# A change to a kernel

A Trainium2 kernel in raw Bass. Each change is traced through the code before it is run; then its result is given, and at the end why.

## The inputs

From the reference program:

~~~python
kernel_name = 'mk_prb_d1_jaxref_r4_e43d69'
_drawn_inputs = setup_inputs
def setup_inputs(seed: int=0):
    np.random.seed(seed)
    _w = jnp.asarray
    def _L0_attn_setup():
        import jax, jax.numpy as jnp
        import numpy as np
        import math
        D_MODEL = 256
        NUM_HEADS = 16
        D_HEAD = D_MODEL // NUM_HEADS
        N_FREQ = D_HEAD // 2 + 1
        COMPRESSION_RATIO = 0.5
        def _spectral_filter(t, mask):
            tf = jnp.fft.rfft(t, axis=-1)
            tf = tf * mask
            return jnp.fft.irfft(tf, n=t.shape[-1], axis=-1).astype(t.dtype)
        key = jax.random.key(seed)
        k_x, k_qkv, k_out, k_b, k_m = jax.random.split(key, 5)
        B, S = (2, 512)
        x = jax.random.normal(k_x, (B, S, D_MODEL), dtype=jnp.float32)
        w_qkv = jax.random.normal(k_qkv, (D_MODEL, 3 * D_MODEL), dtype=jnp.float32) / math.sqrt(D_MODEL)
        w_out = jax.random.normal(k_out, (D_MODEL, D_MODEL), dtype=jnp.float32) / math.sqrt(D_MODEL)
        b_out = jax.random.normal(k_b, (D_MODEL,), dtype=jnp.float32) * 0.01
        init_logit = math.log(COMPRESSION_RATIO / (1.0 - COMPRESSION_RATIO))
        mask_logits = init_logit + 0.1 * jax.random.normal(k_m, (N_FREQ,), dtype=jnp.float32)
        return {'x': x, 'w_qkv': w_qkv, 'w_out': w_out, 'b_out': b_out, 'mask_logits': mask_logits}
    _L0_attn_in = _L0_attn_setup()
    def _L0_ffn_setup():
        import jax, jax.numpy as jnp
        import numpy as np
        import math
        BETA = 0.9
        THRESHOLD = 1.0
        NUM_STEPS = 5
        ALPHA = 2.0
        @jax.custom_vjp
        def spike_fn(u):
            return (u > 0).astype(u.dtype)
        def _spike_fwd(u):
            return (spike_fn(u), u)
        def _spike_bwd(u, g):
            s = jnp.pi / 2.0 * ALPHA * u
            return (g * (ALPHA / 2.0) / (1.0 + s * s),)
        spike_fn.defvjp(_spike_fwd, _spike_bwd)
        key = jax.random.key(seed)
        k1, k2, k3 = jax.random.split(key, 3)
        n_embd = 256
        x = jax.random.normal(k1, (4, 512, n_embd), dtype=jnp.float32)
        W_fc = jax.random.normal(k2, (4 * n_embd, n_embd), dtype=jnp.float32) / math.sqrt(n_embd)
        W_proj = jax.random.normal(k3, (n_embd, 4 * n_embd), dtype=jnp.float32) / math.sqrt(4 * n_embd)
        return {'x': x, 'W_fc': W_fc, 'W_proj': W_proj}
    _L0_ffn_in = _L0_ffn_setup()
    _d = {'L0_attn_x': _L0_attn_in['x'], 'L0_attn_w_qkv': _L0_attn_in['w_qkv'], 'L0_attn_w_out': _L0_attn_in['w_out'], 'L0_attn_b_out': _L0_attn_in['b_out'], 'L0_attn_mask_logits': _L0_attn_in['mask_logits'], 'L0_ffn_W_fc': _L0_ffn_in['W_fc'], 'L0_ffn_W_proj': _L0_ffn_in['W_proj']}
    _x0 = _d['L0_attn_x']
    _d['L0_attn_x'] = jax.random.normal(jax.random.fold_in(jax.random.key(seed), 1), (2, 2048, 256), dtype=_x0.dtype)
    del _x0
    return _d
def setup_inputs(seed=0):
    import zlib
    import numpy as np
    out = dict(_drawn_inputs(seed))
    spreads = {}
    factors = {'L0_attn_b_out': 7.009, 'L0_attn_mask_logits': 35.705}
    for name, (base, spread) in spreads.items():
        noise = np.random.default_rng([zlib.crc32(name.encode()), seed]).standard_normal(out[name].shape)
        drawn = base * np.exp(spread * noise) if base else spread * noise
        out[name] = jnp.asarray(drawn.astype(out[name].dtype))
    for name, factor in factors.items():
        out[name] = (out[name] * factor).astype(out[name].dtype)
    return out
~~~

## The kernel

This version passes the check below. Parts that the changes do not touch are left out, as marked.

~~~python
from contextlib import ExitStack
import numpy as np
import concourse.bass as bass
from concourse import mybir
P = 128
B, S, D = 2, 2048, 256
H, DH = 16, 16
F = 4 * D
NF = DH // 2 + 1
TOK = B * S
KC = D // P
NT = TOK // P
TB = S // P
BLK = 512
NB = TOK // BLK
KT = BLK // P
QB = 2 * H * DH // P
FC = F // P
HALF = S // 2
UNITS = 2 * TB
STEPS = 2 * TB
LEAD = 8
FIRST_MAX = 2 * (UNITS - LEAD)
ALONE = STEPS * (B * H - 1) + LEAD
LAG = 2
PRESETS = 7
WARM = 10
FIRST = 6
PS = 4
QK_BANKS = 2
USES = 3
KEYS = 4 * 16
QUERIES = 4 * 16
SHIFT = 8 * 16
SIDE = 4 * DH
SPIKES = 5
AFTER_COPY = (2, 10, 26)
END_EARLY = [t for t in range(NB) if t % 4 < 3]
END_LATE = [t for t in range(NB) if t % 4 == 3]
END_ORDER = END_EARLY + END_LATE
END_PIECES = (slice(0, 2), slice(2, 3), slice(3, 4))
BETA = 0.9
EPS = 1e-5
SCALE = float(DH) ** -0.5
F32 = mybir.dt.float32
F32R = mybir.dt.float32r
BF16 = mybir.dt.bfloat16
ALU = mybir.AluOpType
ACT = mybir.ActivationFunctionType
AX = mybir.AxisListType.X
def build(nc, x, wqk, wv, wout, bout, logits, wfc, wproj, dft, eye, out):
    with ExitStack() as ctx:
        def sb(name, shape, dt=F32):
            return ctx.enter_context(nc.sbuf_tensor(name, shape, dt))
        def sem(name):
            return ctx.enter_context(nc.semaphore(name))
        qk_dram = nc.dram_tensor("qk_scratch", [2, H, DH, 2, TOK], F32, kind="Internal").ap()
        xnT = sb("xnT", [P, KC, TOK])
        v_all = sb("v_all", [P, NT, D])
        attnT = sb("attnT", [P, KC, TOK])
        counts = sb("counts", [P, NT, D], BF16)
        qst = [sb(f"qst{i}", [P, S], F32R) for i in range(2)]
        kst = [sb(f"kst{i}", [P, S], F32R) for i in range(2)]
        shift_rows = sb("shift_rows", [P, S], F32R)
        ones = sb("ones", [P, P], F32R)
        probs = sb("probs", [P, PS, HALF])
        vst = [sb(f"vst{i}", [P, TB, 32]) for i in range(2)]
        wfc_sb = sb("wfc_sb", [P, KC, F])
        wproj_sb = sb("wproj_sb", [P, FC, D])
        wout_sb = sb("wout_sb", [P, KC, D])
        bout_sb = sb("bout_sb", [P, D])
        ident = sb("ident", [P, P])
        relu_sb = sb("relu_sb", [P, FC, P])
        hid_sb = sb("hid_sb", [P, FC, P])
        y_sb = sb("y_sb", [P, D])
        lif = sb("lif", [P, 7, D])
        o_sb = sb("o_sb", [P, 2, TB // 2, 32])
        o_scaled = sb("o_scaled", [P, TB // 2, 32])
        o_turned = [sb(f"o_turned{i}", [P, D]) for i in range(2)]
        pmax = sb("pmax", [P, TB, 4])
        half_sb = sb("half_sb", [P, BLK])
        nmax = sb("nmax", [P, 8])
        shift = sb("shift", [P, 32])
        shiftT = sb("shiftT", [P, 32])
        rden = sb("rden", [P, TB // 2])
        stats = sb("stats", [P, KT, 6])
        meanvar = sb("meanvar", [P, KT, 2])
        rstd = sb("rstd", [P, 5, KT])
        carrier = sb("carrier", [P, 2])
        filt = sb("filt", [P, 4])
        x_in = attnT[:, 0, 0:2 * KT * D].rearrange("p (b k d) -> p b k d", b=2, k=KT)
        x_norm = attnT[:, 0, 2 * KT * D:4 * KT * D].rearrange("p (b k d) -> p b k d", b=2, k=KT)
        xb = probs[:, 0:2, :].rearrange("p b (c t) -> p b c t", c=KC)
        hilo = [[t.rearrange("p (c t) -> p c t", c=2) for t in
                 (probs[:, 2, :], probs[:, 3, :], relu_sb[:, :, :].rearrange("p f t -> p (f t)"),
                  hid_sb[:, :, :].rearrange("p f t -> p (f t)"))],
                [attnT[:, 1, w * HALF:(w + 1) * HALF].rearrange("p (c t) -> p c t", c=2) for w in range(QB)]]
        early = counts[:, :, :].bitcast(F32).rearrange("p a b -> p (a b)")
        dft_sb, gated_sb, filter_sb = (early[:, k * P:(k + 1) * P] for k in range(3))
# ... lines 100 to 108 left out
        ring = ctx.enter_context(nc.psum_tensor("ring", [P, 3, HALF], F32))
        banks = ctx.enter_context(nc.psum_tensor("banks", [P, 2, BLK], F32))
        po, misc = banks[:, 0, :], banks[:, 1, :]
        even_slot, max_slot, odd_slot = (ring[:, k, :] for k in range(3))
        def first_part(n):
            if n < 2 * TB:
                return n % TB // 2, n // TB * 2 + n % 2
            return TB // 2 + (n - 2 * TB) // 2, n % 2
        def late_copy(g):
            return FIRST < g < ALONE and g % STEPS in AFTER_COPY
        places = {}
        for g in range(0, STEPS * B * H, 2):
# ... lines 121 to 129 left out
        def copies_until(g):
            return sum(late_copy(k) for k in range(0, g + 1, 2))
        def score_slot(g):
            return ring[:, places[g - g % 2][1 + g % 2], :]
        def unit_slot(g):
            return ring[:, places[g - g % 2][0], :]
        def unit_of(s):
            turn, at = divmod((s - LEAD) % UNITS, TB)
            return turn * TB // 2 + at % (TB // 2), at // (TB // 2)
        mx = max_slot.rearrange("p (c e) -> p c e", c=2)
        proj_end = [ring[:, k, :].rearrange("p (k d) -> p k d", k=KT) for k in range(3)]
# ... lines 141 to 174 left out
        half_taken = sem("half_taken")
        half_max = sem("half_max")
# ... lines 177 to 180 left out
        max_step = sem("max_step")
# ... lines 182 to 209 left out
        def use(i, k):
            return USES * i + 2 + k
        DOWN, UP_A, UP_B = range(USES)
        def end_place(t, k):
            return proj_end[(t + (t == NB - 1 and k == KT - 1)) % 3]
        def qk_psum(t, w):
            return mx[:, w - QK_BANKS, :] if t < 5 and w >= QK_BANKS else banks[:, w % QK_BANKS, :]
        block = ctx.enter_context(nc.Block())
        @block.sync
        def _(sp):
# ... lines 220 to 225 left out
            def store_block(t):
                for w in range(QB):
                    g = w % 2
                    sp.wait_ge(lo_done, QB * t + w + 1 + QK_BANKS)
                    for part in range(2):
                        dst = qk_dram[w // 2, g * 8:(g + 1) * 8, :, part, t * BLK:(t + 1) * BLK].rearrange("h d t -> (h d) t")
                        sp.dma_start(dst, hilo[t % 2][w][:, part, :]).then_inc(stored[w][t % 2], 16)
            def load_keys(h, b, piece):
                cols, tok = (slice(at + piece * HALF, at + (piece + 1) * HALF) for at in (0, b * S))
                keys = qk_dram[1, h, :, :, tok].rearrange("d r t -> (d r) t")
                for group in range(4):
                    sp.dma_start(kst[b][group * 2 * DH:(group + 1) * 2 * DH, cols].bitcast(F32),
                                 keys).then_inc(keys_in[b][piece], 16)
            def load_queries(h, b, piece):
                cols, tok = (slice(at + piece * HALF, at + (piece + 1) * HALF) for at in (0, b * S))
                for side in range(2):
                    for part in range(2):
                        r = side * SIDE + part * 2 * DH
                        queries = qk_dram[0, h, :, part:part + 1, tok].broadcast_to([DH, 2, HALF])
                        sp.dma_start(qst[b][r:r + 2 * DH, cols].bitcast(F32), queries).then_inc(queries_in[b][piece], 16)
            def store_shift(n, half):
                sp.wait_ge(shift_turned, n + 1)
                cols = slice(half * HALF, (half + 1) * HALF)
                for side in range(2):
                    dst = shift_rows[side * SIDE:side * SIDE + 2, cols].rearrange("r (t j q) -> r t j q", j=4, q=32)
                    for j in range(4):
                        sp.dma_start(dst[:, :, j, :].bitcast(F32), shiftT[32 * j:32 * j + 16, :]).then_inc(shift_in, 16)
            def move_output(i, half):
                n, h, b = 2 * i + half, i // 2, i % 2
                sp.wait_ge(out_turned, n + 1)
                row, col = h * DH % P, b * S + half * HALF
                dst = attnT[row:row + DH, h * DH // P, col:col + HALF].rearrange("e (t j q) -> e t j q", j=4, q=32)
                for j in range(4):
                    src = o_turned[half][32 * j:32 * j + DH, :].rearrange("e (t q) -> e t q", q=32)
                    sp.dma_start(dst[:, :, j, :], src).then_inc(out_moved[b][half], 16)
            def wait_stored(times):
                for w in range(QB):
                    for k in range(2):
                        sp.wait_ge(stored[w][k], 32 * times)
# ... lines 265 to 280 left out
            def head(h, b, last=False):
                i = 2 * h + b
                if i and not last:
                    sp.wait_ge(exp_done, STEPS * i + 2)
                    load_keys(h + b, 1 - b, 1)
                store_shift(2 * i + 1, 1)
                if i:
                    move_output(i - 1, 1)
                if i and not last:
                    load_queries(h + b, 1 - b, 1)
                if h < H - 1:
                    sp.wait_ge(exp_done, STEPS * i + TB + 2)
                    load_queries(h + 1, b, 0)
                if last:
                    sp.wait_ge(misc_full, use(i - 1, UP_B) + 1)
                    for t in END_LATE:
                        sp.dma_start(ends[t], x_blocks[t]).then_inc(end_x[t], 16)
                if not last:
                    store_shift(2 * i + 2, 0)
                move_output(i, 0)
                if h < H - 1:
                    sp.wait_ge(exp_done, STEPS * i + TB + TB // 2 + 2)
                    load_keys(h + 1, b, 0)
# ... lines 304 to 320 left out
        def _(pool):
# ... lines 322 to 345 left out
            def stage_v(h, b, after):
                pool.wait_ge(pv_done, after)
                pool.tensor_copy(vst[b][:, :, 0:DH],
                                 v_all[:, b * TB:(b + 1) * TB, bass.ds(h * DH, DH)]).then_inc(vst_ready, 1)
# ... lines 350 to 352 left out
            LIF_LINKS = 4 * (SPIKES - 1) + 2
            def square(tile, part, k):
                c = slice(part * FC // 2, (part + 1) * FC // 2)
                pool.wait_ge(misc_taken, use(tile - 1, k) + 1)
                pool.tensor_tensor(hid_sb[:, c], relu_sb[:, c], relu_sb[:, c], ALU.mult).then_inc(squared, 1)
            square(0, 0, UP_A)
            def head(h, b, last=False):
                i = 2 * h + b
                if not last:
                    stage_v(h + b, 1 - b, STEPS * i + PS)
                square(i, 1, UP_B)
                n = LIF_LINKS * i
                pool.wait_ge(misc_taken, use(i, DOWN) + 1)
                pool.tensor_tensor(acc, zeros, zeros, ALU.add)
                pool.tensor_scalar(spks[0], y_sb[:], 1.0, None, ALU.is_gt)
                pool.tensor_scalar(decayed, y_sb[:], BETA, None, ALU.mult).then_inc(lif_step, 1)
                for step in range(1, SPIKES):
                    pool.wait_ge(lif_step, n + 1)
                    pool.tensor_tensor(upd, decayed, y_sb[:], ALU.add).then_inc(lif_step, 1)
                    pool.wait_ge(lif_step, n + 2)
                    pool.tensor_tensor(mem, upd, spks[(step + 1) % 2], ALU.subtract).then_inc(lif_step, 1)
                    pool.wait_ge(lif_step, n + 3)
                    pool.tensor_tensor(acc, acc, spks[(step + 1) % 2], ALU.add).then_inc(lif_step, 1)
                    pool.tensor_scalar(spks[step % 2], mem, 1.0, None, ALU.is_gt)
                    pool.tensor_scalar(decayed, mem, BETA, None, ALU.mult).then_inc(lif_step, 1)
                    n += 4
                pool.wait_ge(lif_step, n + 1)
                pool.tensor_tensor(acc, acc, spks[(SPIKES - 1) % 2], ALU.add).then_inc(lif_step, 1)
                pool.wait_ge(lif_step, n + 2)
                pool.tensor_tensor(carrier[:, 1:2], zeros[:, 0:1], zeros[:, 0:1], ALU.add)
                pool.tensor_copy(counts[:, bass.ds(i, 1), :].rearrange("p a d -> p (a d)"), acc).then_inc(lif_done, 1)
                if not last:
                    square(i + 1, 0, UP_A)
            for h in range(H - 1):
# ... lines 387 to 391 left out
        def _(act):
# ... lines 393 to 396 left out
            def deviation(t):
                act.wait_ge(var_ready, t + 1)
                act.activation(rstd[:, 1, :], rstd[:, 0, :], ACT.Sqrt).then_inc(std_ready, 1)
            def take_transposed(t, p):
                act.wait_ge(tr_done, t + 1 + 2)
                act.wait_ge(xnt_copied, t + 1)
                act.activation(xb[:, p], even_slot.rearrange("p (c e) -> p c e", c=KC),
                               ACT.Copy).then_inc(xb_ready, 1)
            def load_x(t):
                act.wait_ge(ln_done, t - 1)
                act.dma_start(x_in[:, t % 2], x_blocks[t]).then_inc(x_landed[t % 2], 16)
            def take_high(t, w):
                act.wait_ge(qk_ready, QB * t + w + 1)
                if t > 1:
                    act.wait_ge(stored[w][t % 2], 32 * (t // 2))
                act.activation(hilo[t % 2][w][:, 0, :].bitcast(F32R), qk_psum(t, w), ACT.Copy).then_inc(hi_ready, 1)
            def take_v(t):
                act.wait_ge(v_ready, t + 1)
                act.activation(v_all[:, bass.ds(t * KT, KT), :], odd_slot.rearrange("p (k d) -> p k d", k=KT),
                               ACT.Copy).then_inc(v_taken, 1)
# ... lines 417 to 428 left out
                        load_x(t + 3)
                    if t == 4 and w == 1:
                        deviation(6)
                if t < NB - 1:
                    take_transposed(t + 1, (t + 1) % 2)
                if t < 4:
                    deviation(t + 2)
                if t == 4:
                    deviation(7)
                    act.activation(filt[:, 1:2], filt[:, 0:1], ACT.Exp)
                take_v(t)
            def exponentials(g, s):
                act.wait_ge(score_ready, g + 1)
                act.wait_ge(pv_done, g + 1)
                act.activation(probs[:, s % PS, :], score_slot(g), ACT.Exp, scale=SCALE).then_inc(exp_done, 1)
            def take_half(p):
                act.wait_ge(half_ready, p + 1)
                act.wait_ge(half_max, p)
                act.activation(half_sb[:], unit_slot(2 * p)[:, BLK:2 * BLK], ACT.Copy).then_inc(half_taken, 1)
            def take_up(tile, part, k):
                act.wait_ge(misc_full, use(tile - 1, k) + 1)
                act.wait_ge(squared, 2 * tile + part + 1)
                act.activation(relu_sb[:, part * FC // 2:(part + 1) * FC // 2, :],
                               misc.rearrange("p (f t) -> p f t", f=FC // 2), ACT.Relu).then_inc(misc_taken, 1)
            def head(h, b, last=False):
                i = 2 * h + b
                for s in range(FIRST, STEPS + FIRST):
                    if s % 2 == 0 and (s < LEAD or not last):
                        take_half((STEPS * i + s) // 2)
                    if s == 9:
                        take_up(i, 1, UP_B)
                    if s == 25:
                        act.wait_ge(misc_full, use(i, DOWN) + 1)
                        act.wait_ge(lif_done, i + 1)
                        act.activation(y_sb[:], misc[:, 0:D], ACT.Copy).then_inc(misc_taken, 1)
                    if s == 33 and not last:
                        take_up(i + 1, 0, UP_A)
                    if s < STEPS or not last:
                        exponentials(STEPS * i + s, s)
            act.wait_ge(xnt_copied, NB + 2)
            for s in range(FIRST):
                if s % 2 == 0:
                    take_half(s // 2)
                if s in (2, 3):
                    act.wait_ge(stored[s - 2][0], 32 * (NB // 2))
                if s == 1:
                    for w in (2, 3):
                        act.wait_ge(stored[w][0], 32 * (NB // 2))
                    take_up(0, 0, UP_A)
                exponentials(s, s)
            for h in range(H - 1):
                for b in range(B):
                    head(h, b)
            head(H - 1, 0)
            head(H - 1, 1, last=True)
        @block.tensor
        def _(pe):
            def transpose_block(t, p):
                pe.wait_ge(ln_done, t + 1)
                for c in range(KC):
                    for k in range(KT):
                        mm = pe.transpose(even_slot[:, c * BLK + k * P:c * BLK + (k + 1) * P],
                                          x_norm[:, p, k, c * P:(c + 1) * P], ident[:])
                mm.then_inc(tr_done, 1)
            def make_filter():
                pe.wait_ge(filt_dve, 3)
                pe.matmul(odd_slot[:, 0:P], dft_sb, gated_sb, start=True, stop=True).then_inc(filter_done, 1)
            def fold_filter(w):
                pe.wait_ge(filter_taken, 1)
                pe.wait_ge(wqk_in, 16)
                for c in range(KC):
                    mm = pe.matmul(max_slot[:, c * BLK + w * P:c * BLK + (w + 1) * P],
                                   wqk_raw[:, w, c * P:(c + 1) * P], filter_sb,
                                   start=True, stop=True)
                if w == QB - 1:
                    mm.then_inc(fold_done, 1)
            def first_max(n):
                (tile, chunk), c = first_part(n), n % 2
                pe.wait_ge(mx_taken, n + 1)
                if n < 2:
                    pe.wait_ge(lo_done, QB * 4 + QK_BANKS + n + 1 + QK_BANKS)
                if n in (0, TB):
                    pe.wait_ge(keys_in[0][n // TB], KEYS)
                if n in (0, 2 * TB):
                    pe.wait_ge(queries_in[0][n // (2 * TB)], QUERIES)
                pe.matmul(mx[:, c, :], qst[0][:, tile * P:(tile + 1) * P], kst[0][:, chunk * BLK:(chunk + 1) * BLK],
                          start=True, stop=True).then_inc(mx_ready, 1)
            def project_qk(t, p, n=None):
                pe.wait_ge(xb_ready, t + 1)
                for w in range(QB):
                    pe.wait_ge(lo_done, QB * t + w + 1 if t > 5 or (t == 5 and w >= QK_BANKS) else
                               max(QB * (t - 1) + w + 1, 0) + QK_BANKS)
                    for c in range(KC):
                        mm = pe.matmul(qk_psum(t, w), wqk_sb[:, c, w * P:(w + 1) * P], xb[:, p, c, :],
                                       start=(c == 0), stop=(c == KC - 1))
                        if c == KC - 1:
                            mm.then_inc(qk_ready, 1)
                        if n is not None:
                            first_max(n + 2 * w + c)
            def project_v(t, p, n=None, tiles=range(KT)):
                pe.wait_ge(v_taken, t + 1)
                for k in tiles:
                    for c in range(KC):
                        mm = pe.matmul(odd_slot[:, k * D:(k + 1) * D], xb[:, p, c, k * P:(k + 1) * P], wv_sb[:, c, :],
                                       start=(c == 0), stop=(c == KC - 1))
                        if k == KT - 1 and c == KC - 1:
                            mm.then_inc(v_ready, 1)
                        if n is not None:
                            first_max(n + 2 * k + c)
            def next_transpose(t, p):
                pe.wait_ge(xb_ready, t)
                transpose_block(t, p)
            pe.wait_ge(preset, 1)
            for n in range(WARM):
                pe.matmul(max_slot[:, 0:D], lif[:, 4, 0:P], lif[:, 4, :], start=True, stop=True)
            make_filter()
            for w in range(QB // 2):
                fold_filter(w)
            pe.wait_ge(ident_in, 16)
            transpose_block(0, 0)
            for w in range(QB // 2, QB):
                fold_filter(w)
            pe.wait_ge(wv_in, 16)
            pe.wait_ge(xb_ready, 1)
            project_v(0, 0, tiles=range(KT // 2))
            pe.wait_ge(fold_taken, 1)
            for t in range(NB):
                project_qk(t, t % 2, TB * (t - 5) if t > 4 else None)
                if t < NB - 1:
                    next_transpose(t + 1, (t + 1) % 2)
                project_v(t, t % 2, TB * (t - 5) + 8 if t > 4 else None, range(KT) if t else range(KT // 2, KT))
            def rows_of(side):
                return slice(side * SIDE, (side + 1) * SIDE)
            def maximum(g, s, b, c, side):
                (tile, part), rows = unit_of(s), rows_of(side)
                key = (2 * part + c) * BLK
                return pe.matmul(unit_slot(g)[:, c * BLK:(c + 1) * BLK], qst[b][rows, tile * P:(tile + 1) * P],
                                 kst[b][rows, key:key + BLK], start=True, stop=True)
            def scores(g, s, b, side, c):
                half, kt = s // TB, s % TB
                q = half * HALF + c * BLK
                pe.matmul(score_slot(g)[:, c * BLK:(c + 1) * BLK], kst[b][rows_of(side), kt * P:(kt + 1) * P],
                          qst[b][rows_of(side), q:q + BLK], start=True, stop=False)
            def shifted(g, s, side, c):
                q = s // TB * HALF + c * BLK
                mm = pe.matmul(score_slot(g)[:, c * BLK:(c + 1) * BLK], ones[rows_of(side), :],
                               shift_rows[rows_of(side), q:q + BLK], start=False, stop=True)
                if c == 1:
                    mm.then_inc(score_ready, 1)
            def times_v(g, s, b):
                half, kt = s // TB, s % TB
                quarters = probs[:, s % PS, :].rearrange("p (t j q) -> p j t q", j=4, q=32)
                pe.wait_ge(exp_done, g + 1 + 2)
                for j in range(4):
                    mm = pe.matmul(po[32 * j:32 * (j + 1), half * D:(half + 1) * D], vst[b][:, kt, :],
                                   quarters[:, j], start=(kt == 0), stop=(kt == TB - 1))
                mm.then_inc(pv_done, 1)
            def taken(g):
                return FIRST_MAX + 2 + g + 1
            def score_free(x):
                if x == 0:
                    pe.wait_ge(mx_taken, FIRST_MAX + 2)
                elif x == 1:
                    pe.wait_ge(v_taken, NB + 1)
# ... lines 593 to 604 left out
            def pair(h, b, s, last=False, share=None):
                i = 2 * h + b
                g = STEPS * i + s
                ahead = s < LEAD or not last
                mb = b if s < LEAD else 1 - b
                sb_ = b if s < STEPS else 1 - b
                scored = s < STEPS or not last
                even, odd = s % STEPS, (s + 1) % STEPS
                if ahead:
                    if g:
                        pe.wait_ge(exp_done, g + 1)
                    if s == LEAD:
                        pe.wait_ge(keys_in[mb][0], KEYS * (h + 1 + b))
                        pe.wait_ge(queries_in[mb][0], QUERIES * (h + 1 + b))
                    if s == LEAD + TB // 2:
                        pe.wait_ge(keys_in[mb][1], KEYS * (h + 1 + b))
                    if s == LEAD + TB:
                        pe.wait_ge(queries_in[mb][1], QUERIES * (h + 1 + b))
                    maximum(g, s, mb, 0, 0).then_inc(mx_ready, 1)
# ... lines 624 to 628 left out
                if scored:
# ... lines 630 to 635 left out
                    else:
                        score_free(g)
                if scored and (ahead or not share):
                    scores(g, even, sb_, 0, 0)
                    if late_copy(g):
# ... lines 641 to 674 left out
                for v in (s - LAG, s - LAG + 1):
                    if v >= 0 and (v < STEPS or not last):
                        if v % TB == 0:
                            pe.wait_ge(po_taken, 2 * i + v // TB)
                            pe.wait_ge(vst_ready, i + 1 + v // STEPS)
                        times_v(STEPS * i + v, v % STEPS, b if v < STEPS else 1 - b)
            def up(tile, f, side, c):
                return pe.matmul(misc[:, (f % 4) * P:(f % 4 + 1) * P], wfc_sb[rows_of(side), c, f * P:(f + 1) * P],
                                 xnT[rows_of(side), c, tile * P:(tile + 1) * P],
                                 start=(side == 1 and c == 0), stop=(side == 0 and c == KC - 1))
            def down(f, side):
                return pe.matmul(misc[:, 0:D], hid_sb[rows_of(side), f, :], wproj_sb[rows_of(side), f, :],
                                 start=(f == 0 and side == 1), stop=(f == FC - 1 and side == 0))
            def share_of(i, last):
                def share(s, side, c):
                    opens, ends = (side, c) == (1, 0), (side, c) == (0, 1)
                    if opens and last and s > LEAD:
                        pe.wait_ge(score_ready, STEPS * i + s)
                    elif opens:
                        pe.wait_ge(mx_ready, FIRST_MAX + STEPS * i + s)
                    if (side, c) == (0, 0):
                        pe.wait_ge(upper_share, TB * i + s // 2 + 1)
# ... lines 697 to 721 left out
                    if side == 1 and c == (0 if 10 <= s <= 24 else 1):
                        mm.then_inc(upper_share, 1)
                return share
            def head(h, b, last=False):
                share = share_of(2 * h + b, last)
                for s in range(FIRST, STEPS + FIRST, 2):
                    pair(h, b, s, last, (lambda side, c: share(s, side, c)) if s <= 24 or not last else None)
            def up_whole(tile, f):
                for c in range(KC):
                    mm = pe.matmul(misc[:, (f % 4) * P:(f % 4 + 1) * P], wfc_sb[:, c, f * P:(f + 1) * P],
                                   xnT[:, c, tile * P:(tile + 1) * P], start=(c == 0), stop=(c == KC - 1))
                return mm
            pe.wait_ge(wfc_in, 16)
            pe.wait_ge(xnt_copied, NB + 2)
            pe.wait_ge(lo_done, QB * NB + QK_BANKS)
            for f in range(3):
                up_whole(0, f)
            first_share = share_of(0, False)
            for s in range(0, FIRST, 2):
                pair(0, 0, s, share=lambda side, c: first_share(s, side, c))
            for h in range(H - 1):
                for b in range(B):
                    head(h, b)
            head(H - 1, 0)
            head(H - 1, 1, last=True)
            pe.wait_ge(late_in, 32)
            for t in range(NB):
                pe.wait_ge(out_moved[t * BLK // S][t * BLK % S // HALF], 64 * H)
                if t >= 3:
                    pe.wait_ge(end_sum, t - 2)
                for k in range(KT):
                    tok = t * BLK + k * P
                    if t == NB - 1 and k == KT - 1:
                        pe.wait_ge(end_sum, t - 1)
                    for c in range(KC):
                        mm = pe.matmul(end_place(t, k)[:, k, :], attnT[:, c, tok:tok + P], wout_sb[:, c, :],
                                       start=(c == 0), stop=(c == KC - 1))
                    if t == NB - 1 and k + 1 in [part.stop for part in END_PIECES[:-1]]:
                        mm.then_inc(end_proj, 1)
                mm.then_inc(end_proj, 1)
        @block.vector
        def _(dve):
            LN_LINKS = 7
            def block_stats(t):
                base, p = LN_LINKS * t, t % 2
                if t:
                    dve.wait_ge(x_landed[p], 16 * (t // 2 + p))
                for k in range(KT):
                    if t == 0:
                        dve.wait_ge(first_x[k], 16)
                    last = dve.bn_stats(stats[:, k, :], x_in[:, p, k, :])
                last.then_inc(ln_step, 1)
                dve.wait_ge(ln_step, base + 1)
                dve.memset(carrier[:, 0:1], 0.0)
                for k in range(KT):
                    last = dve.bn_aggr(meanvar[:, k, :], stats[:, k, :])
                last.then_inc(ln_step, 1)
                dve.wait_ge(ln_step, base + 2)
                dve.tensor_scalar(rstd[:, 0, :], meanvar[:, :, 1], EPS, None, ALU.add).then_inc(var_ready, 1)
            def block_rstd(t):
                base = LN_LINKS * t
                dve.wait_ge(std_ready, t + 1)
                dve.reciprocal(rstd[:, 2, :], rstd[:, 1, :]).then_inc(ln_step, 1)
                dve.wait_ge(ln_step, base + 3)
                dve.tensor_tensor(rstd[:, 3, :], rstd[:, 2, :], rstd[:, 2, :], ALU.mult).then_inc(ln_step, 1)
                dve.wait_ge(ln_step, base + 4)
                dve.tensor_tensor(rstd[:, 4, :], rstd[:, 3, :], rstd[:, 0, :], ALU.mult).then_inc(ln_step, 1)
                dve.wait_ge(ln_step, base + 5)
                dve.tensor_scalar(rstd[:, 3, :], rstd[:, 4, :], -0.5, 1.5, ALU.mult, ALU.add).then_inc(ln_step, 1)
                dve.wait_ge(ln_step, base + 6)
                dve.tensor_tensor(rstd[:, 4, :], rstd[:, 3, :], rstd[:, 2, :], ALU.mult).then_inc(ln_step, 1)
            def block_scale(t):
                p = t % 2
                dve.wait_ge(ln_step, LN_LINKS * t + 7)
                dve.wait_ge(tr_done, t + 1)
                for k in range(KT):
                    last = dve.tensor_scalar(x_norm[:, p, k, :], x_in[:, p, k, :], meanvar[:, k, 0:1],
                                             rstd[:, 4, k:k + 1], ALU.subtract, ALU.mult)
                last.then_inc(ln_done, 1)
            def normalise(t):
                block_stats(t)
                block_rstd(t)
                block_scale(t)
            def gate_filter():
                dve.wait_ge(filt_act, 1)
                dve.tensor_scalar(filt[:, 2:3], filt[:, 1:2], 1.0, None, ALU.add).then_inc(filt_dve, 1)
                dve.wait_ge(filt_dve, 1)
                dve.reciprocal(filt[:, 3:4], filt[:, 2:3]).then_inc(filt_dve, 1)
                dve.wait_ge(filt_dve, 2)
                dve.wait_ge(dft_in, 16)
                dve.tensor_scalar(gated_sb, dft_sb, filt[:, 3:4], None, ALU.mult).then_inc(filt_dve, 1)
            def first_max(n):
                tile, chunk = first_part(n)
                dve.wait_ge(mx_ready, n + 1)
                dve.tensor_reduce(pmax[:, tile, chunk:chunk + 1], mx[:, n % 2, :], AX, ALU.max).then_inc(mx_taken, 1)
            def even_max(g, s):
                tile, part = unit_of(s)
                dve.wait_ge(mx_ready, FIRST_MAX + g + 1)
                dve.tensor_reduce(pmax[:, tile, 2 * part:2 * part + 1], unit_slot(g)[:, 0:BLK], AX,
                                  ALU.max).then_inc(mx_taken, 1)
            def even_half(g, s):
                tile, part = unit_of(s)
                dve.wait_ge(half_taken, g // 2 + 1)
                dve.tensor_reduce(pmax[:, tile, 2 * part + 1:2 * part + 2], half_sb[:], AX, ALU.max).then_inc(half_max, 1)
            def odd_max(g, s):
                tile, part = unit_of(s)
                if late_copy(g + 1):
                    dve.wait_ge(odd_ready, copies_until(g + 1))
                    dve.tensor_reduce(pmax[:, tile, 2 * part:2 * part + 1], unit_slot(g)[:, 0:BLK], AX,
                                      ALU.max).then_inc(odd_taken, 1)
                    dve.wait_ge(mx_ready, FIRST_MAX + g + 1)
                    dve.tensor_reduce(pmax[:, tile, 2 * part + 1:2 * part + 2], unit_slot(g)[:, BLK:2 * BLK], AX,
                                      ALU.max).then_inc(mx_taken, 1)
                    return
                dve.wait_ge(mx_ready, FIRST_MAX + g + 1)
                dve.tensor_reduce(pmax[:, tile, 2 * part:2 * part + 2],
                                  unit_slot(g).rearrange("p (c e) -> p c e", c=2), AX, ALU.max).then_inc(mx_taken, 1)
            def halve(n, part, chunks):
                dve.wait_ge(mx_taken, chunks + 2)
                dve.tensor_scalar(part, part, 0.5, None, ALU.mult).then_inc(halved, 1)
            def low_part(t, w):
                dve.wait_ge(hi_ready, QB * t + w + 1)
                dve.tensor_tensor(hilo[t % 2][w][:, 1, :].bitcast(F32R), qk_psum(t, w), hilo[t % 2][w][:, 0, :],
                                  ALU.subtract).then_inc(lo_done, 1)
            def split_shift(link, n, half, chunks=None):
                if link == 0:
                    dve.wait_ge(mx_taken, chunks + 2)
                    if n < 2:
                        dve.wait_ge(halved, n + 1)
                    if n:
                        dve.wait_ge(half_max, (chunks - FIRST_MAX) // 2)
                    dve.tensor_reduce(nmax[:], pmax[:, half * 8:half * 8 + 8, :], AX, ALU.max,
                                      negate=True).then_inc(max_step, 1)
                if link == 1:
                    dve.wait_ge(max_step, 2 * n + 1)
                    dve.tensor_copy(shift[:, 0:8].bitcast(F32R), nmax[:]).then_inc(max_step, 1)
                if link == 2:
                    dve.wait_ge(max_step, 2 * n + 2)
                    dve.tensor_tensor(shift[:, 8:16].bitcast(F32R), nmax[:], shift[:, 0:8],
                                      ALU.subtract).then_inc(shift_split, 1)
                if link == 3:
                    dve.wait_ge(shift_split, n + 1)
                    if n:
                        dve.wait_ge(shift_in, SHIFT * n)
                    else:
                        dve.wait_ge(shift_blank, 1)
                    dve.transpose(shiftT[:], shift[:]).then_inc(shift_turned, 1)
            dve.memset(o_scaled[:, :, DH:32], 0.0).then_inc(o_blank, 1)
            dve.memset(shift[:, 16:32], 0.0).then_inc(shift_blank, 1)
            block_stats(0)
            gate_filter()
            block_rstd(0)
            block_scale(0)
            normalise(1)
            for t in range(NB):
                if t == NB - 1:
                    halve(0, pmax[:, 0:8, :], 2 * TB)
                    for link in range(4):
                        split_shift(link, 0, 0, 2 * TB)
                for w in range(QB):
                    if t > 4:
                        for n in range(2):
                            first_max(TB * (t - 5) + 2 * w + n)
                    low_part(t, w)
                    if t == 4 and w < 3:
                        (block_stats, block_rstd, block_scale)[w](6)
                if t < 4:
                    normalise(t + 2)
                if t == 4:
                    normalise(7)
                if t > 4:
                    for n in range(8):
                        first_max(TB * (t - 5) + 8 + n)
            def take_output(h, b, half):
                n = 2 * (2 * h + b) + half
                dve.wait_ge(pv_done, (n + 1) * TB + PS)
                dve.transpose(o_sb[:, half, :, :].rearrange("p t e -> p (t e)"),
                              po[:, half * D:(half + 1) * D]).then_inc(po_taken, 1)
            def weigh_output(n):
                dve.wait_ge(po_taken, n + 1)
                dve.reciprocal(rden[:], o_sb[:, n % 2, :, DH]).then_inc(den_ready, 1)
            def scale_output(n):
                dve.wait_ge(den_ready, n + 1)
                dve.tensor_tensor(o_scaled[:, :, 0:DH], o_sb[:, n % 2, :, 0:DH],
                                  rden[:, :].rearrange("p (t a) -> p t a", a=1).broadcast_to([P, TB // 2, DH]),
                                  ALU.mult).then_inc(normalised, 1)
            def turn_output(n):
                dve.wait_ge(normalised, n + 1)
                if n >= 2:
                    past = n // 2 - 1
                    dve.wait_ge(out_moved[past % 2][n % 2], 64 * (past // 2 + 1))
                else:
                    dve.wait_ge(o_blank, 1)
                dve.transpose(o_turned[n % 2][:], o_scaled[:, :, :].rearrange("p t e -> p (t e)")).then_inc(out_turned, 1)
            def end_bias_of(t):
                dve.wait_ge(end_x[t], 16)
                dve.tensor_tensor(ends[t], ends[t], bout_sb[:, :].rearrange("p (k d) -> p k d", k=1).broadcast_to([P, KT, D]),
                                  ALU.add).then_inc(end_bias, 1)
            def end_base_of(t):
                dve.wait_ge(end_bias, END_ORDER.index(t) + 1)
                dve.wait_ge(lif_done, min(4 * t + 5, NT + 1))
                dve.scalar_tensor_tensor(out=ends[t], in0=counts[:, t * KT:(t + 1) * KT, :], scalar=1.0 / SPIKES,
                                         in1=ends[t], op0=ALU.mult, op1=ALU.add).then_inc(end_base, 1)
            halve(1, pmax[:, TB // 2:TB, 0:2], FIRST_MAX)
            for s in range(0, FIRST, 2):
                even_max(s, s)
                even_half(s, s)
                odd_max(s + 1, s + 1)
            def beside_maxima(h, b, s, last):
                i = 2 * h + b
                g = STEPS * i + s
                if s == FIRST and i:
                    scale_output(2 * i - 1)
                if s == LEAD + 2:
                    for link in range(4):
                        split_shift(link, 2 * i + 1, 1, FIRST_MAX + g - 2)
                if s == LEAD + 4 and i:
                    turn_output(2 * i - 1)
                if s == TB + LAG:
                    take_output(h, b, 0)
                if s == TB + LAG + 2:
                    weigh_output(2 * i)
                if s == TB + LAG + 4:
                    scale_output(2 * i)
                if s == LEAD + TB + 2 and not last:
                    for link in range(4):
                        split_shift(link, 2 * i + 2, 0, FIRST_MAX + g - 2)
                if s == LEAD + TB + 4:
                    turn_output(2 * i)
                if s == STEPS + LAG:
                    take_output(h, b, 1)
                if s == STEPS + LAG + 2:
                    weigh_output(2 * i + 1)
            def head(h, b, last=False):
                for s in range(FIRST, STEPS + FIRST, 2):
                    g = STEPS * (2 * h + b) + s
                    if s < LEAD or not last:
                        even_max(g, s)
                    beside_maxima(h, b, s, last)
                    if s < LEAD or not last:
                        even_half(g, s)
                        odd_max(g + 1, s + 1)
                    if last and s == LEAD + 2:
                        dve.wait_ge(late_in, 32)
                        for t in END_EARLY:
                            end_bias_of(t)
                    if last and s == LEAD + TB:
                        for t in END_LATE:
                            end_bias_of(t)
                    if last and LEAD + TB < s <= LEAD + TB + 12:
                        end_base_of((s - LEAD - TB) // 2 - 1)
            for h in range(H - 1):
                for b in range(B):
                    head(h, b)
            head(H - 1, 0)
            head(H - 1, 1, last=True)
            scale_output(2 * B * H - 1)
            turn_output(2 * B * H - 1)
            for t in range(NB):
                if t in (0, NB - 3):
                    end_base_of(NB - 2 + (t > 0))
                dve.wait_ge(end_base, t + 1)
                for part in ((slice(0, KT),) if t < NB - 1 else END_PIECES):
                    dve.wait_ge(end_proj, t + 1 + (END_PIECES.index(part) if t == NB - 1 else 0))
                    dve.tensor_tensor(ends[t][:, part, :], end_place(t, part.start)[:, part, :], ends[t][:, part, :],
                                      ALU.add).then_inc(end_sum, 1)
FREQS = list(range(NF)) + list(range(1, DH // 2))
def real_dft():
    e = np.arange(DH)
    rows = np.zeros((DH, DH))
    for r, f in enumerate(FREQS):
        weight = (1.0 if f in (0, DH // 2) else 2.0) / DH
        wave = np.cos if r < NF else np.sin
        rows[r] = np.sqrt(weight) * wave(2 * np.pi * f * e / DH)
    full = np.zeros((P, P), np.float32)
    for g in range(P // DH):
        full[g * DH:(g + 1) * DH, g * DH:(g + 1) * DH] = rows
    return full
def kernel(L0_attn_x, L0_attn_w_qkv, L0_attn_w_out, L0_attn_b_out, L0_attn_mask_logits, L0_ffn_W_fc, L0_ffn_W_proj):
    import concourse.bacc as bacc
    from concourse.bass_utils import run_bass_kernel_spmd
    w_qkv = np.asarray(L0_attn_w_qkv)
    wqk = w_qkv[:, 0:2 * D].T.reshape(QB, P, D).transpose(1, 0, 2)
    arrays = {
        "x": np.asarray(L0_attn_x),
        "wqk": wqk,
        "wv": w_qkv[:, 2 * D:3 * D],
        "wout": np.asarray(L0_attn_w_out),
        "bout": np.asarray(L0_attn_b_out),
        "logits": np.asarray(L0_attn_mask_logits)[FREQS * (P // DH)].reshape(P, 1),
        "wfc": np.asarray(L0_ffn_W_fc).T,
        "wproj": np.asarray(L0_ffn_W_proj).T,
        "dft": real_dft(),
        "eye": np.eye(P, dtype=np.float32),
    }
    arrays = {name: np.ascontiguousarray(a) for name, a in arrays.items()}
    nc = bacc.Bacc("TRN2", target_bir_lowering=False, num_devices=1, dynamic_dma_scratch_size=2048)
    args = {
        name: nc.dram_tensor(name, a.shape, mybir.dt.from_np(a.dtype), kind="ExternalInput").ap()
        for name, a in arrays.items()
    }
    out = nc.dram_tensor("out", (B, S, D), F32, kind="ExternalOutput").ap()
    build(nc, out=out, **args)
    r = run_bass_kernel_spmd(nc, [arrays], core_ids=[0])
    return r.results[0]["out"]
~~~

## The check

Each version is built for the chip and then run in the instruction-level simulator with its race detector on. The run must end, and the outputs must be finite and agree with the reference within bounds. A version can fail by a data race, a semaphore race, a deadlock, NaN or inf, wrong values, a read of memory that it has not written, or a refusal by the build. The simulator fills memory that was never written with NaN and refuses most reads of bytes that still belong to an earlier tile.

## Change 1, to the kernel above

~~~diff
--- before.py
+++ after.py
@@ -19,7 +19,7 @@
 HALF = S // 2
 UNITS = 2 * TB
 STEPS = 2 * TB
-LEAD = 8
+LEAD = 10
 FIRST_MAX = 2 * (UNITS - LEAD)
 ALONE = STEPS * (B * H - 1) + LEAD
 LAG = 2
@@ -503,6 +503,8 @@
                 if w == QB - 1:
                     mm.then_inc(fold_done, 1)
             def first_max(n):
+                if n >= FIRST_MAX:
+                    return
                 (tile, chunk), c = first_part(n), n % 2
                 pe.wait_ge(mx_taken, n + 1)
                 if n < 2:
@@ -811,6 +813,8 @@
                 dve.wait_ge(dft_in, 16)
                 dve.tensor_scalar(gated_sb, dft_sb, filt[:, 3:4], None, ALU.mult).then_inc(filt_dve, 1)
             def first_max(n):
+                if n >= FIRST_MAX:
+                    return
                 tile, chunk = first_part(n)
                 dve.wait_ge(mx_ready, n + 1)
                 dve.tensor_reduce(pmax[:, tile, chunk:chunk + 1], mx[:, n % 2, :], AX, ALU.max).then_inc(mx_taken, 1)
@@ -922,7 +926,7 @@
                 dve.wait_ge(lif_done, min(4 * t + 5, NT + 1))
                 dve.scalar_tensor_tensor(out=ends[t], in0=counts[:, t * KT:(t + 1) * KT, :], scalar=1.0 / SPIKES,
                                          in1=ends[t], op0=ALU.mult, op1=ALU.add).then_inc(end_base, 1)
-            halve(1, pmax[:, TB // 2:TB, 0:2], FIRST_MAX)
+            halve(1, pmax[:, TB // 2:FIRST_MAX // 2 - TB // 2, 0:2], FIRST_MAX)
             for s in range(0, FIRST, 2):
                 even_max(s, s)
                 even_half(s, s)
@@ -932,7 +936,7 @@
                 g = STEPS * i + s
                 if s == FIRST and i:
                     scale_output(2 * i - 1)
-                if s == LEAD + 2:
+                if s == LEAD:
                     for link in range(4):
                         split_shift(link, 2 * i + 1, 1, FIRST_MAX + g - 2)
                 if s == LEAD + 4 and i:
@@ -943,7 +947,7 @@
                     weigh_output(2 * i)
                 if s == TB + LAG + 4:
                     scale_output(2 * i)
-                if s == LEAD + TB + 2 and not last:
+                if s == LEAD + TB and not last:
                     for link in range(4):
                         split_shift(link, 2 * i + 2, 0, FIRST_MAX + g - 2)
                 if s == LEAD + TB + 4:
@@ -965,11 +969,11 @@
                         dve.wait_ge(late_in, 32)
                         for t in END_EARLY:
                             end_bias_of(t)
-                    if last and s == LEAD + TB:
+                    if last and s == TB + 8:
                         for t in END_LATE:
                             end_bias_of(t)
-                    if last and LEAD + TB < s <= LEAD + TB + 12:
-                        end_base_of((s - LEAD - TB) // 2 - 1)
+                    if last and TB + 8 < s <= TB + 20:
+                        end_base_of((s - TB - 8) // 2 - 1)
             for h in range(H - 1):
                 for b in range(B):
                     head(h, b)
~~~

### Trace

1. Hunks in order.
- `LEAD = 10`: `FIRST_MAX` becomes 2*(32-10) = 44 (was 48) and `ALONE` 32*31+10. It moves `unit_of`, `taken`, `score_free`, the `keys_in`/`queries_in` waits and the `last` limits.
- PE `first_max`: returns for n >= 44. Touches `mx`, `mx_ready`.
- DVE `first_max`: the same return. Touches `pmax`, `mx_taken`.
- `halve(1, ...)`: slice is now tiles 8 to 22-8 = 14.
- `split_shift` for n = 2i+1: moved from `LEAD + 2` to `LEAD`; the argument `FIRST_MAX + g - 2` stays.
- `split_shift` for n = 2i+2: moved from `LEAD + TB + 2` to `LEAD + TB`; argument stays.
- End biases and bases: `LEAD + TB` rewritten as `TB + 8`. Touches `ends`, `end_bias`, `end_base`.

2. Are all maxima of the first head still covered? `first_part(n)` gives tiles 0..7, chunks 0..3 for n = 0..31. For n = 32..43 it gives tiles 8..13, chunks 0 and 1. `unit_of(s)`: s=0 gives (0-10)%32 = 22, turn 1, at 6, so tile 14 part 0. s=1 is tile 15 part 0, s=2 is tile 8 part 1, and s=9 is at 15, tile 15 part 1. Chunks 0 and 1 of tiles 14 and 15 therefore come from units 0 and 1. Coverage is complete.

3. Do the two returns agree? At t=7 PE runs `project_qk` with n=32, giving 32..39, then `project_v` with n=40, giving 40..47, of which 44..47 return. DVE runs 32..39 and then `first_max(TB * (t - 5) + 8 + n)`, 40..47, with the same cut. Both issue 44. `v_ready` is attached to the matmul before the call, so it is kept. `score_free(0)` waits `mx_taken` at `FIRST_MAX + 2` = 46, which is the two initial counts that `mx_taken >= n + 1` implies, plus 44. The count is reachable.

4. Does `halve` scale the right entries? First maxima use all 128 rows, both duplicate sides, while `maximum` uses 64. Tiles 8..13 chunks 0:2 are the doubled ones. Tiles 14 and 15 come from 64-row units and must not be halved. `pmax[:, 8:14, 0:2]` is exact, and `halve` waits `mx_taken` 46.

5. Main counters. `even_max` and `odd_max` each add one `mx_taken` per unit, so after unit k (global number) the value is 46+k+1. DVE waits `mx_ready` at `FIRST_MAX + g + 1`; `taken(g)` is `FIRST_MAX + 2 + g + 1`. `even_half` adds one `half_max` per even unit, p+1 after unit 2p. `take_half` on ACT and `even_half` share the limit `s < LEAD or not last`. These balance. Parts of `pair`, `score_free` and `share` are left out and are not guessed.

6. Loads. PE now waits `keys_in` and `queries_in` at s = 10, 18 and 26. Units 0 and 1 of a head now read key piece 0, tiles 14 and 15. SP replaces `kst[b]` piece 0 only after `exp_done >= 32i + 26` of head i, long after those units, since the scores that follow them on PE are already exponentiated. `load_queries` for piece 1 of 1-b follows `exp_done >= 32i + 2`, after the earlier head on that batch. No overwrite shows up.

7. Moved output work. `turn_output(2i-1)` goes to s = 14 and `turn_output(2i)` to s = 30. `scale_output` stays at s = 6 and 22, so each turn still lies between one scale and the next. SP's `move_output(i - 1, 1)` precedes `load_queries` needed by PE at s = 26, and DVE's s = 14 needs nothing from that load. No cycle appears. `TB + 8` = 24 equals the old `LEAD + TB`, and `LEAD + 2` for the early biases moves to s = 12.

8. Does the first moved `split_shift` wait for everything it reads? At s = 10, g = 32i+10, so `chunks` = 44+32i+8. Link 0 runs `dve.wait_ge(mx_taken, chunks + 2)`, i.e. 54+32i. By step 5 this is met when unit 32i+7 is taken. It then runs `dve.wait_ge(half_max, (chunks - FIRST_MAX) // 2)`, i.e. 16i+4, met by the half of unit s = 6. After that, `tensor_reduce(nmax[:], pmax[:, 8:16, :], ...)`.
With LEAD = 10 the second half of `pmax` is finished by units 8 and 9. Unit 8 is at 14: `even_max` writes `pmax[14, 2]` and `even_half` writes `pmax[14, 3]`. Unit 9 writes `pmax[15, 2:4]`. The needed values are `mx_taken` 56+32i and `half_max` 16i+5. The waits fall short by two and one.
In the old code s was also 10 and LEAD 8: units 0..7 were needed, and g-2 covered exactly those.

9. Could DVE queue order or another wait order these? DVE's sequence is `even_half(8)`, `odd_max(9)`, `even_max(10)`, link 0. All are on one engine, but the Trainium skill's VectorE page says the drain does not make a same-engine read-after-write safe and that a semaphore is needed. It also measures one intervening DVE op as removing the stale read. That helps the values here, since `even_max(10)` sits between, but it is not a semaphore order.
Other waits: `odd_max(9)` waits for PE's unit 9, whose first half reuses unit 8's slot, so unit 8's `even_max` may be ordered through PE by unseen lines. `even_half(8)` comes after that on DVE. Its `half_max` value 16i+5 is awaited in print only by ACT's `take_half(5)` (`act.wait_ge(half_max, p)`), which feeds `even_half(10)`, issued after link 0. `even_max(10)` waits only `mx_ready` of unit 10, incremented by PE's `maximum`, the first matmul after PE's `exp_done >= g + 1`, which is score 8's exponential. In ACT's order that exponential precedes `take_half(5)`. No printed chain carries `even_half(8)` to link 0, nor `odd_max(9)`.

10. The second moved call: s = 26, `chunks` = 44+32i+24, covering through unit 23. Half 0 (tiles 0..7) now belongs to units 10..25. Unit 24 writes `pmax[6, 2]` and `[6, 3]`; unit 25 writes `pmax[7, 2:4]`. Link 0 reads `pmax[:, 0:8, :]` under waits two units short. The same hole recurs in every head but the last.

11. Do later links close it? Link 1 waits `max_step`, which follows the reduce. It cannot order the writes before it. The rest of this kernel waits on its own engine's semaphore before each dependent read (`halved`, `max_step`, `ln_step`, `den_ready`), so the missing pair is a departure from its discipline.

12. Weighing. Counts, coverage, halving, loads and end work hold. The fault is the unchanged `g - 2` beside the call moved two steps earlier: reads of `pmax` written by units 8 and 9 (and 24 and 25) with no semaphore between. It is met first in head 0 at s = 10. Values may well come out right because DVE runs in order with an op between, so wrong numbers rank below it. The forecast is a data race on `pmax`, unless the detector accepts DVE queue order.

Verdict before the run: it fails with a data race (chance of passing: 8 in 100).

### Result

The version failed with a data race.

~~~text
RaceCondition: Single-core race (core 0)
READ(pmax) without proper synchronization with prior op WRITE(pmax) which is DVE instruction #253, but this READ is only synchronized with DVE instructions through #252.
Prior Instruction I-26084 : DVE TensorReduce wait:S[half_taken]>=5 out=[dt.float32@pmax_set+59:[[64, 128], [1, 1]]] in=[dt.float32@half_sb_set:[[512, 128], [1, 512]]] op=AluOpType.max axis=AxisListType.X  update:S[half_max]++1
Current Instruction I-26094 : DVE TensorReduce wait:S[half_max]>=4 out=[dt.float32@nmax_set:[[8, 128], [1, 8]]] in=[dt.float32@pmax_set+32:[[64, 128], [4, 8], [1, 4]]] op=AluOpType.max axis=AxisListType.X negate=True  update:S[max_step]++1
~~~

## Trying a fix

Steps 8 and 10 found it: the writer of `pmax_set+59`, tile 14 chunk 3, is `even_half(8)`, and the reader's `S[half_max]>=4` needs 5. Dropping `- 2` from both moved calls raises `mx_taken` and `half_max` by two and one.

~~~diff
--- before.py
+++ after.py
@@ -939,5 +939,5 @@
                 if s == LEAD:
                     for link in range(4):
-                        split_shift(link, 2 * i + 1, 1, FIRST_MAX + g - 2)
+                        split_shift(link, 2 * i + 1, 1, FIRST_MAX + g)
                 if s == LEAD + 4 and i:
                     turn_output(2 * i - 1)
@@ -950,5 +950,5 @@
                 if s == LEAD + TB and not last:
                     for link in range(4):
-                        split_shift(link, 2 * i + 2, 0, FIRST_MAX + g - 2)
+                        split_shift(link, 2 * i + 2, 0, FIRST_MAX + g)
                 if s == LEAD + TB + 4:
                     turn_output(2 * i)
~~~

At s = 10 link 0 now waits `mx_taken` 56+32i and `half_max` 16i+5, the counts of units 0 to 9; at s = 26 the waits reach unit 25. Apart from the two initial counts of `mx_taken`, every counted increment is issued earlier on DVE, in the last head too, so no deadlock arises there. The uncounted `even_max(10)` follows `odd_max(9)` in queue order, as in the old pattern. The left-out slot plan under the new `LEAD` remains the main risk. Chance of passing: 82 in 100.

The patched version passed the check.

The pass confirms both raised arguments together; neither hunk was tested alone, and the patched version was not run on a chip. The patch cures the fault with exact thresholds: the moved calls stay at `LEAD` and `LEAD + TB`, and no part of the change is given up. Link 0 only loses the freedom to start before units 8 and 9, or 24 and 25, finish. The left-out slot plan, which the forecast doubted, held.

## Why change 1 failed

The rule, borne out by the run, is that a wait or an explicit drain must order a reduce after the last write of its input on the same engine, the wait by a count that includes that write or by a chain through another engine; DVE queue order alone does not satisfy the check for such a read. The VectorE skill page likewise denies that the drain makes a read-after-write safe. Before the change, `FIRST_MAX + g - 2` at `LEAD + 2` counted precisely the units needed.

On a chip (not run), harm is unlikely in every head but the last: other reductions, `even_max(10)` last, stand between, and that page measured one intervening DVE op as removing the stale read. In the last head `if s < LEAD or not last:` skips that call, so `odd_max(9)` stands directly before link 0.

The trace in hindsight. Step 8 decided it, and its two shortfalls are what the patch supplies. Step 12's doubt whether the detector accepts DVE queue order is settled: it does not. The message names only the half of unit 8; unit 9's write and the second call in step 10 were exposed by the same arithmetic, though no run showed them separately. Step 9's possible order through PE for unit 8's `even_max` rests on left-out lines of `pair`. Its sequence with `even_max(10)` between, and step 12's "with an op between", do not hold in the last head, where that call is not issued. The pass of the patched version, which keeps those edits, agrees with what steps 2 to 6 conclude on coverage, halving, counts and loads.

To carry over. When a lead constant changes or a reduce is moved to another step, recompute the semaphore thresholds of the reduce from the last units that write the entries it reads, even where writer and reader share the Vector queue.
